# A change to a kernel

A Trainium2 kernel in raw Bass. Each change is traced through the code before it is run; then its result is given, and at the end why.

## The inputs

From the reference program:

~~~python
kernel_name = 'mk_recurrent_d4_jaxref_r8_c0a422'
~~~

The reference program's inputs, by name, type and shape:

~~~text
L0_attn_hidden_states: float32 [2, 1024, 128]
L0_attn_w_q: float32 [32, 128]
L0_attn_w_k: float32 [32, 128]
L0_attn_w_v: float32 [32, 128]
L0_attn_w_o: float32 [128, 32]
L0_attn_gate: float32 [1]
L0_attn_memory: float32 [32, 32]
L0_attn_memory_norm: float32 [32]
L0_ffn_cond: float32 [4, 512, 64]
L0_ffn_mask: float32 [4, 512]
L0_ffn_W_shared: float32 [128, 128]
L0_ffn_W_expert: float32 [128, 128]
L0_ffn_W_gate: float32 [128, 7]
L0_ffn_bias: float32 [128]
L1_attn_W_in: float32 [128, 512]
L1_attn_b_in: float32 [512]
L1_attn_W_xp: float32 [256, 64]
L1_attn_b_xp: float32 [64]
L1_attn_W_dt: float32 [256, 128]
L1_attn_b_dt: float32 [128]
L1_attn_W_out: float32 [256, 128]
L1_attn_b_out: float32 [128]
L1_attn_A_log: float32 [64]
L1_attn_D: float32 [128]
L1_ffn_norm_weight: float32 [128]
L1_ffn_router_w: float32 [8, 128]
L1_ffn_sw1: float32 [128, 512]
L1_ffn_sb1: float32 [512]
L1_ffn_sw2: float32 [512, 128]
L1_ffn_sb2: float32 [128]
L1_ffn_ew1: float32 [8, 128, 512]
L1_ffn_eb1: float32 [8, 512]
L1_ffn_ew2: float32 [8, 512, 128]
L1_ffn_eb2: float32 [8, 128]
L2_attn_w_G: float32 [8, 4, 128]
L2_attn_b_G: float32 [8, 4]
L2_attn_w_K: float32 [8, 64, 128]
L2_attn_w_V: float32 [8, 64, 128]
L2_attn_w_Q: float32 [8, 64, 128]
L2_attn_w_O: float32 [512, 128]
L2_attn_init_K_rec: float32 [4, 32, 64]
L2_attn_init_V_rec: float32 [4, 32, 64]
L2_ffn_W_r: float32 [128, 128]
L2_ffn_W_k: float32 [128, 128]
L2_ffn_W_v: float32 [128, 128]
L2_ffn_mu_r: float32 [128]
L2_ffn_mu_k: float32 [128]
L3_attn_w_qkv: float32 [192, 128]
L3_attn_w_out: float32 [128, 64]
L3_attn_b_out: float32 [128]
L3_ffn_router_w: float32 [16, 128]
L3_ffn_router_bias: float32 [16]
L3_ffn_up_proj: float32 [16, 128, 64]
L3_ffn_gate_proj: float32 [16, 128, 64]
L3_ffn_down_proj: float32 [16, 64, 128]
L3_ffn_sh_gate: float32 [128, 128]
L3_ffn_sh_up: float32 [128, 128]
L3_ffn_sh_down: float32 [128, 128]
~~~

## The kernel

This version passes the check below. Parts that the changes do not touch are left out, as marked.

~~~python
from contextlib import ExitStack
import numpy as np
import concourse.bass as bass
from concourse import mybir
ALU = mybir.AluOpType
ACT = mybir.ActivationFunctionType
AX = mybir.AxisListType
F32 = mybir.dt.float32
BF16 = mybir.dt.bfloat16
U32 = mybir.dt.uint32
B, T, D = 2, 1024, 128
P = 128
GT = 512
G = T // GT
CT = 128
# ... lines 16 to 22 left out
ST = 64
E1, H1 = 8, 512
HJ = H1 // P
# ... lines 26 to 31 stand in the diff
VT_JOBS = [[range(0, 8), range(8, 16), range(16, 17)], [range(17, 25), range(25, 33)]]
ROUTE3_STEPS = [{6: 1, 7: 1, 9: 2, 10: 3}, {0: 3, 1: 4}]
# ... lines 34 to 40 stand in the diff
PACK1 = [("win", 512), ("wdt", 2 * D), ("wxp", 2 * ST), ("wout", 2 * D), ("rw", E1), ("sw1", H1), ("sw2", HJ * D)]
BIAS1 = [("bin", 4), ("bdt", 1), ("bout", 1), ("dskip", 1), ("wn", 1), ("sb1", HJ), ("sb2", 1), ("eb1", E1 * HJ)]
SMALL1 = [("alog", 1), ("bxp", 1)]
PACK2 = [("wg", 32), ("wkv", NH * 128), ("wq", NH * DK), ("wo", 4 * D), ("init", NE * L),
# ... lines 45 to 66 stand in the diff
    return (np.concatenate([c[n].astype(np.float32) for n, _ in CONST], 1),
            np.concatenate([b[n].astype(mybir.dt.np(BF16)) for n, _ in CONSTB], 1))
def columns(pack):
    at, out = 0, {}
# ... lines 71 to 76 left out
        self.sem, self.count, self.reached = sem, 0, reached
    def step(self, *milestone, by=1):
        self.count += by
        if milestone:
            self.reached[milestone] = (self.sem.name, self.count)
        return self.sem, by
def four_layers(nc, known, x_in, cf, cb, p0, s0, p1, b1, s1, eb2, ew1, ew2, p2, bg, p3, wout3, out):
    reached = {}
    with ExitStack() as ctx:
        def sb(name, shape, dt=F32):
            return ctx.enter_context(nc.sbuf_tensor(name, shape, dt))
        sems = {}
        def sem(name):
            sems[name] = ctx.enter_context(nc.semaphore(name))
            return sems[name]
        def at(*milestone):
            name, value = known.get(milestone, ("next_x", 16))
            return sems[name], value
        def packed(tile, pack):
            where, _ = columns(pack)
# ... lines 97 to 114 left out
        K, KB = packed(const, CONST), packed(constb, CONSTB)
        ident = K["ident"]
        center = K["center"]
        mean = K["mean"]
        ones = K["ones"][0:ST]
        causal = K["causal"]
# ... lines 121 to 128 stand in the diff
        flag = sb("flag", [P, 4])
        half0 = sb("half0", [P, 1])
# ... lines 131 to 144 left out
        used, ends = [0], []
        def take(shape, parts=P, dt=F32):
            n = int(np.prod(shape))
            words = n if dt == F32 or dt == U32 else (n + 1) // 2
            v = room[0:parts, used[0]:used[0] + words]
            used[0] += words
            ends.append(used[0])
            if dt != F32:
                v = v.bitcast(dt)
            names = "abcd"[:len(shape)]
            if len(shape) == 1:
                return v
            return v.rearrange(f"p ({' '.join(names)}) -> p {' '.join(names)}", **dict(zip(names, shape)))
        used[0] = 0
# ... lines 159 to 182 left out
        L1_END = used[0]
# ... lines 184 to 202 left out
        used[0] = 0
        abc = take([NE, GB, L + 1])
        spare_a = used[0]
# ... lines 206 to 222 stand in the diff
        xs = take([3, GT])
        spare_d = used[0]
        yt = take([4, GT])
        xk = take([GT])
        of = xk
        used[0] = 0
# ... lines 229 to 239 left out
        used[0] = L1_END
# ... lines 241 to 244 left out
        used[0] = spare_b
# ... lines 246 to 250 left out
        used[0] = spare_a
        p3b = take([2, T])
        pt3 = take([2, C, P])
        ot3 = take([2, C, DK])
# ... lines 255 to 261 stand in the diff
        once_p = Steps(sem("once_tensor"), reached)
        once_v, once_a = Steps(sem("once_vector"), reached), Steps(sem("once_scalar"), reached)
        prog = {(e, l): Steps(sem(f"l{l}_{e}"), reached) for l in range(4)
                for e in ("tensor", "vector", "scalar", "gpsimd")}
        def gs(g):
            return slice(g * GT, (g + 1) * GT)
        def cs(c):
            return slice(c * CT, (c + 1) * CT)
        with nc.Block() as block:
            @block.sync
            def _(sp):
                xv = x_in.rearrange("b p t -> (b p) t")
                for name, pieces in (
# ... lines 275 to 279 left out
                    for dst, src in pieces:
                        sp.dma_start(dst, src).then_inc(ready[name], 16)
                sp.wait_ge(ready["first"], 16 * 5)
            @block.tensor
            def _(pe):
                pe.wait_ge(ready["input"], 16 * 2)
                for g in range(G):
                    nc.tensor.matmul(bank[g][:], center[:], x0[:, gs(g)], start=True, stop=True).then_inc(
                        *once_p.step("first xc", g))
                for g in range(G):
                    pe.wait_ge(*at("first sq", g))
                    nc.tensor.matmul(bank[G + g][:], mean[:], sq[:, g], start=True, stop=True).then_inc(
                        *once_p.step("first var", g))
            @block.gpsimd
            def _(pool):
# ... lines 295 to 300 left out
            def _(dve):
# ... lines 302 to 311 left out
                nc.vector.tensor_scalar(half0[:], W0["bias"], 0.5, None, ALU.mult).then_inc(*v.step())
# ... lines 313 to 341 left out
        with nc.Fori(0, B) as b:
            with nc.Block(no_gpsimd_drain=True) as block:
                rings = {"quick": [0, 1, 2, 3], "slow": [4, 5, 6, 7]}
                turn = {"quick": 0, "slow": 0}
                owner = {}
# ... lines 347 to 355 left out
                def _(sp):
# ... lines 357 to 366 left out
                def _(pe):
                    now = [0]
                    growing = set()
                    def step(*m):
                        growing.discard(m)
                        return prog["tensor", now[0]].step(*m)
                    def fresh(ring, *job):
                        while True:
                            i = rings[ring][turn[ring] % 4]
                            turn[ring] += 1
                            if owner.get(i) not in growing:
# ... lines 378 to 388 stand in the diff
                        pe.wait_ge(*at("x", l, g) if l else (next_x, 16))
                        src = x if l else x0
                        mm(fresh("slow", "xc", l, g)[:], center[:], src[:, gs(g)]).then_inc(*step("xc", l, g))
                    def variance(l, g):
                        pe.wait_ge(*at("sq", l, g))
                        mm(fresh("quick", "var", l, g)[:], mean[:], sq[:, g]).then_inc(*step("var", l, g))
# ... lines 395 to 539 left out
                    def layer2_rec(g):
# ... lines 541 to 548 left out
                        def spread(n):
                            he = n % NH * NE + n // NH
                            mm(fresh("quick", "gb", g, n)[:], sel_he[:, he:he + 1].to_broadcast([96, P]), g3[:]).then_inc(
                                *step("gb", g, n))
                        def project(n):
                            e, h = n // NH, n % NH
                            if h == 0:
                                accs[e] = fresh("slow", "gkv", g, e)
                            pe.wait_ge(*at("xs", g, n))
                            i = mm(accs[e][:], W2["wkv"][:, h * 128:(h + 1) * 128], xs[:, n % 3], start=h == 0,
                                   stop=h == NH - 1)
                            i.then_inc(*step("gkv", g, n))
# ... lines 561 to 571 left out
                    def layer2_att(g):
                        pe.wait_ge(*at("xk", g))
                        mm(fresh("quick", "r2", g)[:], W2["wr"], xr[:]).then_inc(*step("r2", g))
                        mm(fresh("quick", "k2", g)[:], W2["wk"], xk[:]).then_inc(*step("k2", g))
                        for n, blocks in enumerate(VT_JOBS[g]):
                            o = fresh("quick", "vt", g, n)
                            pe.wait_ge(*at("rec", g, NE - 1))
                            for k, blk in enumerate(blocks):
                                src = rec[64:128, blk, 1:L + 1].rearrange("p c e -> p (c e)")
# ... lines 581 to 645 stand in the diff
                            pe.wait_ge(ready["three"], 32)
                        pe.wait_ge(*at("xn", 3, g))
                        o = fresh("quick", "rt3", g)
                        for c in range(C):
                            i = mm(o[:, c * E3:(c + 1) * E3], xg[:, cs(c)], W3["rw"])
                        i.then_inc(*step("rt3", g))
                        yield
                        mm(fresh("quick", "qk3", g)[:], W3["wqk"], xg).then_inc(*step("qk3", g))
# ... lines 654 to 658 left out
                    def layer3(g):
                        xg = xn[3][:, gs(g)]
                        def score(c):
                            n = g * C + c
                            halves = (n + 4) // 4
                            pe.wait_ge(*at("k3", g))
                            for k in range(halves):
                                keys = min(GT, (n + 1) * CT - k * GT)
                                o = fresh("quick", "s3", n, k)
                                last = k == halves - 1
                                i = mm(o[:, 0:keys], q3[:, n * CT:(n + 1) * CT], k3[:, k * GT:k * GT + keys],
                                       stop=not last)
                                if last:
                                    i = mm(o[:, keys - CT:keys], identb[:], above[:], start=False)
                                i.then_inc(*step("s3", n, k))
                        def turned(c):
                            n = g * C + c
                            for k in range((n + 4) // 4):
                                o = fresh("quick", "pt3", n, k)
                                pe.wait_ge(*at("e3", n, k))
                                for j in range(min(4, n + 1 - 4 * k)):
                                    i = nc.tensor.transpose(o[:, cs(j)], p3b[:, n % 2, k * GT + j * CT:
                                                                             k * GT + (j + 1) * CT], ident[:])
                                i.then_inc(*step("pt3", n, k))
# ... lines 683 to 764 left out
                def psum(*job):
                    return bank[known.get(job + ("bank",), 0)]
                @block.scalar
                def _(act):
                    now = [0]
                    def step(*m):
                        return prog["scalar", now[0]].step(*m)
                    def after(*needs):
                        s = prog["scalar", now[0]]
                        if not s.count and now[0]:
                            s = prog["scalar", now[0] - 1]
                        if s.count:
                            act.wait_ge(s.sem, s.count)
                        for m in needs:
                            act.wait_ge(*at(*m))
                    def fn(o, i, f, bias=0.0, scale=1.0, **kw):
                        return nc.scalar.activation(o, i, f, bias=bias, scale=scale, **kw)
# ... lines 782 to 834 left out
                    def layer1(g):
                        def relus(e):
                            for j in range(1, HJ, 2):
# ... lines 838 to 843 left out
                                bias = W1["sb1"][:, j:j + 1] if e == E1 else W1["eb1"][:, e * HJ + j:e * HJ + j + 1]
# ... lines 845 to 850 left out
                        for j in range(4):
                            after(("xr", g, j), *([("tx1", g, j - 2)] if j >= 2 else [("tx1", 0, j + 2)] if g else []))
                            fn(tx[:, j % 2], psum("xr", g, j)[:], ACT.Tanh, scale=0.5,
                               bias=half1[:, j:j + 1]).then_inc(*step("tx", g, j))
# ... lines 855 to 858 left out
                        fn(dab[:], dab[:], ACT.Exp, scale=-1.0).then_inc(*step())
                        after()
                        fn(dab[:], dab[:], ACT.Ln, bias=1.0).then_inc(*step("dab", g))
                        after(("bx", g))
                        fn(bx[:, gs(g)], psum("bx", g)[0:ST], ACT.Identity, bias=S1["bxp"]).then_inc(
                            *step("bx", g, "read"))
                        fn(xd[:], xn[1][:, gs(g)], ACT.Identity, bias=W1["bout"], scale=W1["dskip"]).then_inc(
# ... lines 866 to 870 left out
                        fn(decay[:, gs(g)], psum("md", g)[0:ST], ACT.Exp, scale=neg_a[:]).then_inc(
# ... lines 872 to 876 left out
                        fn(ssum[:], psum("ss", g)[:], ACT.Copy).then_inc(*step("ssum", g))
                        reached[("ss", g, "read")] = reached[("ssum", g)]
                        after(("cbt", g))
                        fn(cbt1[:, g], psum("cbt", g)[0:E1], ACT.Copy).then_inc(*step("cbt_s", g))
# ... lines 881 to 886 left out
                    def gates(g):
                        after(("gt", g), *([("g3", 0)] if g else []))
                        fn(gfm[:, 0], psum("gt", g)[0:32], ACT.Exp, scale=-1.0, bias=neg_bg[:]).then_inc(
                            *step("gt", g, "read"))
                    def layer2_rec(g):
# ... lines 892 to 901 stand in the diff
                            fn(abc[:, e, :, 1:L + 1],
                               psum("ga", g, e)[:].rearrange("p (l c) -> p l c", c=L), ACT.Relu, scale=-1.0,
                               bias=1.0).then_inc(*step("abc", g, e))
                            reached[("ga", g, e, "read")] = reached[("abc", g, e)]
                        def summed(e):
                            after(("gkv", g, e * NH + NH - 1))
                            if e == 0 and g == 0:
                                act.wait_ge(*at("chains"))
                            fn(rec[:, 1 + g * GB:1 + (g + 1) * GB, 1:L + 1, e],
# ... lines 911 to 927 stand in the diff
                        after(("k2", g))
                        fn(kr[:], psum("k2", g)[:], ACT.Relu).then_inc(*step("k2", g, "read"))
# ... lines 930 to 974 stand in the diff
                        fn(k3[:, gs(g)], psum("qk3", g)[DK:P], ACT.Copy).then_inc(*step("k3", g))
# ... lines 976 to 978 left out
                        fn(v3[:, g * C:(g + 1) * C], psum("v3", g)[:, 0:C * DK].rearrange(
                            "p (c k) -> p c k", k=DK), ACT.Copy).then_inc(*step("v3_s", g))
                        reached[("v3", g, "read")] = reached[("v3_s", g)]
                        after(("gdiff3", g))
                        fn(w3s[:, g * C:(g + 1) * C, 1], w3s[:, g * C:(g + 1) * C, 0], ACT.Exp).then_inc(
                            *step("gexp3", g))
                    def layer3(g):
                        def probs(c):
                            n = g * C + c
                            halves = (n + 4) // 4
                            needs = [("mx3", n)]
                            if n >= 2:
                                needs.append(("pt3", n - 2, (n + 2) // 4 - 1))
                            after(*needs)
                            for k in range(halves):
                                keys = min(GT, (n + 1) * CT - k * GT)
                                fn(p3b[:, n % 2, k * GT:k * GT + keys], psum("s3", n, k)[:, 0:keys], ACT.Exp,
                                   bias=sm3[:, n, 0:1], accum_out=sm3[:, n, 1 + k:2 + k]).then_inc(
                                    *step("e3", n, k))
                                reached[("s3", n, k, "read")] = reached[("e3", n, k)]
                        def turned(c):
                            n = g * C + c
                            halves = (n + 4) // 4
                            for k in range(halves):
                                kc = min(4, n + 1 - 4 * k)
                                after(("pt3", n, k), *([("pv3", n - 1, (n + 3) // 4 - 1)] if n else []))
                                fn(pt3[:, k, 0:kc], psum("pt3", n, k)[:, 0:kc * CT].rearrange(
                                    "p (a b) -> p a b", b=CT), ACT.Copy).then_inc(*step("pt3_s", n, k))
# ... lines 1007 to 1013 stand in the diff
                                k = units[i]
                                needs = [("gate3", g, k)]
                                if i >= 2:
                                    needs.append(("hg3", g, units[i - 2]))
                                elif g:
                                    needs.append(("hg3", 0, EP3 - 1))
                                after(*needs)
                                fn(tg3[:, i % 2], psum("gate3", g, k)[:], ACT.Tanh, scale=0.5).then_inc(
                                    *step("tg3", g, k))
                            if i == 2:
                                after(("ct3", g))
                                fn(ct3[:, g], psum("ct3", g)[0:48].bitcast(BF16)[:, 0:GT], ACT.Copy).then_inc(
# ... lines 1026 to 1043 left out
                            if i == len(units):
                                after(("ob3", g))
                                fn(o3[:, g], psum("ob3", g)[0:DK], ACT.Copy).then_inc(*step("o3_s", g))
# ... lines 1047 to 1062 left out
                def _(dve):
                    now = [0]
                    v = nc.vector
                    def step(*m):
                        return prog["vector", now[0]].step(*m)
                    def after(*needs):
                        s = prog["vector", now[0]]
                        if not s.count and now[0]:
                            s = prog["vector", now[0] - 1]
                        if s.count:
                            dve.wait_ge(s.sem, s.count)
                        for m in needs:
                            dve.wait_ge(*at(*m))
# ... lines 1076 to 1342 left out
                    def layer2_rec(g):
                        side = shift(g)
                        for n in range(NE * NH):
# ... lines 1346 to 1360 left out
                            if n % NH == NH - 1 and n // NH >= 1:
                                scan(g, n // NH - 1)
                        scan(g, NE - 1)
                    def scan(g, e):
                        after(("gkv_s", g, e), ("abc", g, e))
                        r = rec[:, 1 + g * GB:1 + (g + 1) * GB].rearrange("p l c e -> p (l c) e")[:, :, e]
# ... lines 1367 to 1407 stand in the diff
                        after(("rt3", g))
                        v.tensor_tensor(lg3[:, cc], psum("rt3", g)[:, 0:C * E3].rearrange("p (c k) -> p c k", k=E3),
                                        W3["rb"].rearrange("p (a k) -> p a k", a=1).to_broadcast([P, C, E3]),
                                        ALU.add).then_inc(*step("rt3", g, "read"))
                        yield
                        top2(g, lg3, top3, idx3, idf3, E3)
# ... lines 1414 to 1420 left out
                        v.reciprocal(w3s[:, cc, 2], w3s[:, cc, 0]).then_inc(*step())
# ... lines 1422 to 1447 left out
                    def layer3(g):
                        def maxima(c):
                            n = g * C + c
                            halves = (n + 4) // 4
                            for k in range(halves):
                                keys = min(GT, (n + 1) * CT - k * GT)
                                after(("s3", n, k))
                                i = v.tensor_reduce(sm3[:, n, (3 if halves == 2 else 0) + k:][:, 0:1],
                                                    psum("s3", n, k)[:, 0:keys], AX.X, ALU.max, negate=True)
                                i.then_inc(*step(*(("mx3", n) if halves == 1 else ())))
                            if halves == 2:
                                after()
                                v.tensor_tensor(sm3[:, n, 0:1], sm3[:, n, 3:4], sm3[:, n, 4:5], ALU.min).then_inc(
                                    *step("mx3", n))
# ... lines 1462 to 1533 left out
                def _(pool):
                    now = [1]
                    def step(*m):
                        return prog["gpsimd", now[0]].step(*m)
                    for g in range(G):
# ... lines 1539 to 1550 left out
                        nc.gpsimd.tensor_tensor(xi[:, 1, gs(g)], xi[:, 1, gs(g)], sr[:, 1], ALU.mult).then_inc(
                            *step("z", g))
# ... lines 1553 to 1563 stand in the diff
                    nc.sync.sem_clear(s)
            nc.all_engine_barrier()
    return reached
def kernel(**inputs):
# ... lines 1568 to 1572 left out
    def col(v, p=P):
# ... lines 1574 to 1577 left out
        return np.concatenate(pieces, axis=1)
# ... lines 1579 to 1611 left out
    def build(known):
        nc = bacc.Bacc("TRN2", target_bir_lowering=False, num_devices=1)
        args = [nc.dram_tensor(k, v.shape, mybir.dt.from_np(v.dtype), kind="ExternalInput").ap() for k, v in given.items()]
        args.append(nc.dram_tensor("out_x", (B, P, T), F32, kind="ExternalOutput").ap())
        return nc, four_layers(nc, known, *args)
    _, known = build({})
    nc, _ = build(known)
    r = run(nc, [given], core_ids=[0])
    return np.ascontiguousarray(r.results[0]["out_x"].transpose(0, 2, 1))
~~~

## The check

Each version is built for the chip and then run in the instruction-level simulator with its race detector on. The run must end, and the outputs must be finite and agree with the reference within bounds. A version can fail by a data race, a semaphore race, a deadlock, NaN or inf, wrong values, a read of memory that it has not written, or a refusal by the build. The simulator fills memory that was never written with NaN and refuses most reads of bytes that still belong to an earlier tile.

## Change 1, to the kernel above

~~~diff
--- before.py
+++ after.py
@@ -26,6 +26,7 @@
 NH, NE, L, DK = 8, 4, 32, 64
 NB = T // L
 GB = GT // L
+MB = GB // 2
 E3, H3 = 16, 64
 EP3 = E3 // 2
 NEG = -1e30
@@ -34,7 +35,7 @@
 NORM0, VAR0 = {0: 0, 3: 1}, {5: 0, 6: 1}
 LAG = 0
 HID_UNDER = 4096
-ROOM = 24200
+ROOM = 25000
 PACK0 = [("wqk", 2 * DM), ("wkvg", KVG), ("wsh", D), ("wex", D), ("bias", 1), ("mnorm", DM),
          ("gate", 1)]
 SMALL0 = [("mem", DM + 1), ("wo", D)]
@@ -45,22 +46,20 @@
          ("wr", D), ("wk", D), ("wv", D), ("mur", 1), ("muk", 1)]
 PACK3 = [("wqk", 2 * DK), ("wv", DK), ("bout", 1), ("rw", E3), ("rb", E3), ("gate", E3 * H3), ("up", E3 * H3),
          ("down", EP3 * D), ("shg", D), ("shu", D), ("shd", D)]
-CONST = [("ident", P), ("center", P), ("mean", P), ("causal", P), ("ones", P), ("iota", E3)]
-CONSTB = [("ident", P), ("above", P), ("sel_q", P), ("cage", NE * 2 * L), ("sel_p", EP3 * P), ("sel_e", NE),
-          ("sel_he", NH * NE)]
+CONST = [("ident", P), ("center", P), ("mean", P), ("causal", P), ("ones", P), ("iota", E3), ("older", L * NE),
+         ("older_t", L), ("newer_t", L)]
+CONSTB = [("ident", P), ("above", P), ("sel_p", EP3 * P), ("sel_e", NE), ("sel_he", NH * NE)]
 def constants():
     k = np.arange(P)
     eye = np.eye(P, dtype=np.float32)
     c = dict(ident=eye, center=eye - np.float32(1 / D), mean=np.full((P, P), 1 / D, np.float32),
              causal=(k[:, None] <= k[None]).astype(np.float32), ones=np.ones((P, P), np.float32),
              iota=np.repeat(np.arange(E3, dtype=np.float32)[None], P, 0))
-    q, key = np.arange(L), np.arange(2 * L)
-    cage = np.zeros((P, 2 * L), np.float32)
-    cage[:L] = np.where((key[None] > q[:, None]) & (key[None] <= q[:, None] + L), 0, NEG)
+    c["older"] = (k[None] // NE > k[:, None] % L).astype(np.float32)
+    c["older_t"] = (k[:, None] // NE > np.arange(L)[None]).astype(np.float32)
+    c["newer_t"] = 1 - c["older_t"]
     col = np.arange(P)
     b = dict(ident=eye, above=np.where(k[None] > k[:, None], np.float32(NEG), np.float32(0)),
-             sel_q=(k[:, None] == col[None] % L).astype(np.float32),
-             cage=np.repeat(cage, NE, 1),
              sel_p=(k[:, None, None] % 16 == 2 * np.arange(EP3)[None, :, None] + col[None, None] // H3).reshape(P, -1),
              sel_e=k[:, None] % NE == np.arange(NE)[None],
              sel_he=k[:, None] % 32 == np.arange(32)[None])
@@ -121,8 +120,8 @@
         iota8 = K["iota"]
         identb = KB["ident"]
         above = KB["above"]
-        sel_q = KB["sel_q"][0:L]
-        cage = KB["cage"][0:L]
+        older = K["older"].bitcast(U32)
+        older_t, newer_t = K["older_t"], K["newer_t"]
         sel_p = KB["sel_p"][0:48].rearrange("p (a b) -> p a b", b=P)
         sel_e = KB["sel_e"][0:96]
         sel_he = KB["sel_he"][0:96]
@@ -206,17 +205,19 @@
         rec = take([NB + 1, L + 1, NE])
         vt = take([NB + 1, DK])
         spare_b = used[0]
-        qf = take([GB, NH, L], DK)
-        prob = take([4, 2, 4 * 2 * L])
-        pt = take([3, GT])
-        smx = take([4, 6])
+        qf = take([GB, NH // 2, L])
+        krep = take([GB + 1, L * NE])
+        prob = take([3, 4, L * NE])
+        raw = take([2, 4, P])
+        pt0 = take([2, 4, P])
+        pt1 = take([2, 4, P])
+        smx = take([4, 12])
         spare_c = used[0]
         dx = take([GT])
         xr = take([GT])
         kr = dx
         tr = take([GT])
-        assert used[0] <= L1_END
-        used[0] = L1_END
+        used[0] = max(used[0], L1_END)
         gfm = take([2, GT], 32)
         gb = take([2, GT], 32, BF16)
         g3 = take([GT], 96, BF16)
@@ -255,7 +256,8 @@
         o3 = take([2, GT], DK)
         assert used[0] <= spare_b, (used[0], spare_b)
         assert max(ends) <= ROOM, ends
-        bank = [ctx.enter_context(nc.psum_tensor(f"bank{i}", [P, GT], F32)) for i in range(8)]
+        banks = ctx.enter_context(nc.psum_tensor("bank", [P, 8, GT], F32))
+        bank = [banks[:, i] for i in range(8)]
         ready = {n: sem(f"loaded_{n}") for n in ("input", "first", "one", "experts", "two", "three")}
         next_x, stores = sem("next_x"), sem("stores")
         once = Steps(sem("once"), reached)
@@ -378,11 +380,22 @@
                                 break
                         if job[0] in ("ff", "s", "o3"):
                             growing.add(job)
-                        if i in owner:
-                            pe.wait_ge(*at(*owner[i], "read"))
+                        emptied(i)
                         owner[i] = job
                         reached[job + ("bank",)] = i
                         return bank[i]
+                    def emptied(i):
+                        if i in owner:
+                            pe.wait_ge(*at(*owner[i], "read"))
+                    def fresh_pair(*job):
+                        turn["quick"] += turn["quick"] % 2
+                        i = rings["quick"][turn["quick"] % 4]
+                        turn["quick"] += 2
+                        for k in (i, i + 1):
+                            emptied(k)
+                            owner[k] = job
+                        reached[job + ("bank",)] = i
+                        return bank[i], bank[i + 1]
                     def mm(o, lhsT, rhs, start=True, stop=True):
                         return nc.tensor.matmul(o, lhsT, rhs, start=start, stop=stop, skip_group_check=True)
                     def norm(l, g):
@@ -581,65 +594,67 @@
                                 i = nc.tensor.transpose(o[:, k * DK:(k + 1) * DK], src, ident[64:128, 64:128])
                             i.then_inc(*step("vt", g, n))
                         pv_bank = {}
-                        def score(l):
-                            lb = g * GB + l
-                            o = fresh("quick", "s2", g, l)
-                            mm(o[:].rearrange("p (a b) -> p a b", a=2), sel_q[:],
-                               cage[:].rearrange("p (a b) -> p a b", a=1).to_broadcast([L, 2, NE * 2 * L]), stop=False)
-                            if l == 0:
+                        def score(m):
+                            o = fresh_pair("s2", g, m)
+                            if m == 0:
                                 pe.wait_ge(*at("qf", g, 3))
-                            for hg in range(2):
-                                i = mm(o[:, hg * 256:hg * 256 + 256],
-                                       qf[:, l, 4 * hg:4 * hg + 4].rearrange("p h q -> p (h q)"),
-                                       rec[0:64, lb:lb + 2, 1:L + 1].rearrange("p b c e -> p b (c e)"),
-                                       start=False, stop=hg == 1)
-                            i.then_inc(*step("s2", g, l))
-                        def turned(l):
-                            o = fresh("quick", "pt", g, l)
-                            pe.wait_ge(*at("prob", g, l))
-                            for blk in range(2):
-                                for hg in range(2):
-                                    k = (blk * 2 + hg) * P
-                                    i = nc.tensor.transpose(o[:, k:k + P], prob[:, l % 4, hg, blk * P:(blk + 1) * P],
-                                                            ident[:])
-                            i.then_inc(*step("pt", g, l))
-                        def value(l):
-                            if l % 2 == 0:
-                                pv_bank[0] = fresh("slow", "pv", g, l // 2)
-                                if l == 0:
+                                pe.wait_ge(*at("krep", g, NE - 1))
+                            for li in range(2):
+                                l = 2 * m + li
+                                lb = g * GB + l
+                                mm(o[0][:, li * 256:li * 256 + 256], qf[0:64, l].rearrange("p j q -> p (j q)"),
+                                   rec[0:64, lb:lb + 2, 1:L + 1].rearrange("p b c e -> p b (c e)"))
+                                i = mm(o[1][:, li * 256:li * 256 + 256], qf[64:128, l].rearrange("p j q -> p (j q)"),
+                                       krep[64:128, l:l + 2].rearrange("p b k -> p (b k)"))
+                            i.then_inc(*step("s2", g, m))
+                        def turned(m):
+                            o = fresh("slow", "pt", g, m)
+                            pe.wait_ge(*at("prob", g, m))
+                            for k in range(4):
+                                i = nc.tensor.transpose(o[:, k * P:(k + 1) * P], prob[:, m % 3, k], ident[:])
+                            i.then_inc(*step("pt", g, m))
+                        def value(m):
+                            if m % 2 == 0:
+                                pv_bank[0] = fresh("slow", "pv", g, m // 2)
+                                if m == 0:
                                     pe.wait_ge(*at("vt_s", g, len(VT_JOBS[g]) - 1))
-                            o = pv_bank[0][0:DK, (l % 2) * 256:(l % 2) * 256 + 256]
-                            pe.wait_ge(*at("pt_s", g, l))
-                            for blk in range(2):
-                                i = mm(o, vt[:, g * GB + l + blk], pt[:, l % 3, blk * 256:(blk + 1) * 256],
-                                       start=blk == 0, stop=blk == 1)
-                            i.then_inc(*step("pv", g, l))
+                            pe.wait_ge(*at("pt0", g, m))
+                            pe.wait_ge(*at("pt1", g, m))
+                            for li in range(2):
+                                lb = g * GB + 2 * m + li
+                                cols = slice((m % 2) * 256 + li * P, (m % 2) * 256 + (li + 1) * P)
+                                for blk, keys in enumerate((pt0, pt1)):
+                                    for par in range(2):
+                                        i = mm(pv_bank[0][par * 64:par * 64 + 64, cols], vt[:, lb + blk],
+                                               keys[:, m % 2, par * 2 + li], start=blk == 0, stop=blk == 1)
+                            i.then_inc(*step("pv", g, m))
                         def project(half):
                             if half == 0:
                                 pv_bank[1] = fresh("slow", "s", 2, g)
                             t = slice(half * GT // 2, (half + 1) * GT // 2)
-                            pe.wait_ge(*at("yt", g, 4 * half + 3))
+                            pe.wait_ge(*at("yt", g, 2 * half + 1))
                             for j in range(4):
                                 i = mm(pv_bank[1][:, t], W2["wo"][:, cs(j)], yt[:, j, t], start=j == 0, stop=j == 3)
                             i.then_inc(*(step("s", 2, g) if half else step()))
                         entry = entry3(0)
-                        for l in range(GB + 7):
-                            if l == 2:
+                        for m in range(MB + 4):
+                            if m == 1:
                                 o = fresh("slow", "v2", g)
                                 pe.wait_ge(*at("kr", g))
                                 mm(o[:], W2["wv"], kr[:]).then_inc(*step("v2", g))
-                            if l == 6 and g == 0:
+                            if m == 3 and g == 0:
                                 gates(1)
-                            if l >= 6 and g == 1:
+                            if m >= 3 and g == 1:
                                 next(entry, None)
-                            if l < GB:
-                                score(l)
-                            if 3 <= l < GB + 3:
-                                turned(l - 3)
-                            if 5 <= l < GB + 5:
-                                value(l - 5)
-                            if l == 15 or l == GB + 6:
-                                project(l // 18)
+                            if m < MB:
+                                score(m)
+                            if 3 <= m < MB + 3:
+                                turned(m - 3)
+                            if 4 <= m:
+                                value(m - 4)
+                            if m == MB + 1:
+                                project(0)
+                        project(1)
                     def entry3(g):
                         xg = xn[3][:, gs(g)]
                         if g == 0:
@@ -892,10 +907,9 @@
                         if g == 0:
                             after(("x", 2, 1))
                         def query(j):
-                            after(("q2", g, j), *([("s2", 0, GB - 1)] if g else []))
-                            for half in range(2):
-                                fn(qf[:, :, 2 * j + half], psum("q2", g, j)[half * 64:half * 64 + 64].rearrange(
-                                    "p (l q) -> p l q", q=L), ACT.Copy, scale=DK ** -0.5).then_inc(*step("qf", g, j))
+                            after(("q2", g, j), *([("s2", 0, MB - 1)] if g else []))
+                            fn(qf[:, :, j], psum("q2", g, j)[:].rearrange("p (l q) -> p l q", q=L), ACT.Copy,
+                               scale=DK ** -0.5).then_inc(*step("qf", g, j))
                             reached[("q2", g, j, "read")] = reached[("qf", g, j)]
                         def decays(e):
                             after(("ga", g, e), *([("rec", 0, NE - 1)] if g else []))
@@ -911,17 +925,31 @@
                                psum("gkv", g, e)[:].rearrange("p (l c) -> p l c", c=L), ACT.Copy).then_inc(
                                 *step("gkv_s", g, e))
                             reached[("gkv", g, e, "read")] = reached[("gkv_s", g, e)]
+                        def again(e):
+                            after(("rec", g, e), *([("s2", 0, MB - 1)] if g else []))
+                            fn(krep[64:128, 1:GB + 1].rearrange("p b (c e) -> p b c e", e=NE)[:, :, :, e],
+                               rec[0:64, 1 + g * GB:1 + (g + 1) * GB, 1:L + 1, e], ACT.Copy).then_inc(
+                                *step("krep", g, e))
+                        def first_block():
+                            after(*([("s2", 0, MB - 1)] if g else []))
+                            fn(krep[64:128, 0].rearrange("p (c e) -> p c e", e=NE), rec[0:64, g * GB, 1:L + 1],
+                               ACT.Copy).then_inc(*step())
                         coming = (2, 1) if g == 0 else (3, 0)
                         for i in range(4):
                             decays(i)
                             if i == 3:
                                 summed(0)
                             query(i)
+                        first_block()
                         square(*coming)
                         summed(1)
                         rsqrt(*coming)
                         summed(2)
+                        again(0)
                         summed(3)
+                        again(1)
+                        again(2)
+                        again(3)
                     def layer2_att(g):
                         after(("r2", g))
                         fn(tr[:], psum("r2", g)[:], ACT.Tanh, scale=0.5).then_inc(*step("r2", g, "read"))
@@ -930,45 +958,49 @@
                         after()
                         fn(kr[:], kr[:], ACT.Square).then_inc(*step("kr", g))
                         for n, blocks in enumerate(VT_JOBS[g]):
-                            after(("vt", g, n), *([("pv", 0, GB - 1)] if g else []))
+                            after(("vt", g, n), *([("pv", 0, MB - 1)] if g else []))
                             k = len(blocks)
                             fn(vt[:, blocks[0]:blocks[0] + k], psum("vt", g, n)[:, 0:k * DK].rearrange(
                                 "p (a b) -> p a b", b=DK), ACT.Copy).then_inc(*step("vt_s", g, n))
                             reached[("vt", g, n, "read")] = reached[("vt_s", g, n)]
-                        def probs(l):
-                            needs = [("mx2", g, l)]
-                            if l >= 4:
-                                needs.append(("pt", g, l - 4))
+                        def probs(m):
+                            needs = [("mx2", g, m)]
+                            if m >= 3:
+                                needs.append(("pt", g, m - 3))
                             elif g == 1:
-                                needs.append(("pt", 0, GB - 1))
+                                needs.append(("pt", 0, MB - 1))
                             after(*needs)
-                            for hg in range(2):
-                                fn(prob[:, l % 4, hg], psum("s2", g, l)[:, hg * 256:hg * 256 + 256], ACT.Exp,
-                                   bias=smx[:, l % 4, hg:hg + 1],
-                                   accum_out=smx[:, l % 4, 2 + hg:3 + hg]).then_inc(*step("e2", g, l))
-                            reached[("s2", g, l, "read")] = reached[("e2", g, l)]
-                        def turned(l):
-                            needs = [("pt", g, l)]
-                            if l >= 3:
-                                needs.append(("pv", g, l - 3))
+                            i = known.get(("s2", g, m, "bank"), 0)
+                            for par in range(2):
+                                for li in range(2):
+                                    k = par * 2 + li
+                                    fn(prob[:, m % 3, k], bank[i + par][:, li * 256 + P:li * 256 + 2 * P], ACT.Exp,
+                                       bias=smx[:, m % 4, k:k + 1],
+                                       accum_out=smx[:, m % 4, 4 + k:5 + k]).then_inc(*step("e2", g, m))
+                            reached[("s2", g, m, "read")] = reached[("e2", g, m)]
+                        def turned(m):
+                            needs = [("pt", g, m)]
+                            if m >= 2:
+                                needs += [("pt0", g, m - 2), ("pt1", g, m - 2)]
                             elif g == 1:
-                                needs.append(("pv", 0, GB - 1))
+                                needs += [("pt0", 0, MB + m - 2), ("pt1", 0, MB + m - 2)]
                             after(*needs)
-                            fn(pt[:, l % 3], psum("pt", g, l)[:], ACT.Copy).then_inc(*step("pt_s", g, l))
-                            reached[("pt", g, l, "read")] = reached[("pt_s", g, l)]
+                            fn(raw[:, m % 2], psum("pt", g, m)[:].rearrange("p (k q) -> p k q", q=P), ACT.Copy).then_inc(
+                                *step("raw", g, m))
+                            reached[("pt", g, m, "read")] = reached[("raw", g, m)]
                         ahead = entry3(0)
-                        for l in range(GB + 3):
-                            if l == 6:
+                        for m in range(MB + 3):
+                            if m == 3:
                                 after(("of", g), *([("x", 3, 0)] if g else []))
                                 fn(tz[:], of[:], ACT.Tanh, scale=0.25).then_inc(*step("tz", 2, g))
-                            if l == 7 and g == 0:
+                            if m == 4 and g == 0:
                                 gates(1)
-                            if l >= 7 and g == 1:
+                            if m >= 4 and g == 1:
                                 next(ahead, None)
-                            if l < GB:
-                                probs(l)
-                            if l >= 3:
-                                turned(l - 3)
+                            if m < MB:
+                                probs(m)
+                            if m >= 3:
+                                turned(m - 3)
                     def entry3(g):
                         after(("qk3", g), *([("gkv", 1, NE * NH - 1)] if g == 0 else []))
                         fn(q3[:, gs(g)], psum("qk3", g)[0:DK], ACT.Copy, scale=DK ** -0.5).then_inc(*step())
@@ -1007,7 +1039,7 @@
                                 reached[("pt3", n, k, "read")] = reached[("pt3_s", n, k)]
                         units = [EP3] + list(range(EP3))
                         if g == 0:
-                            after(("pv", 1, GB - 1))
+                            after(("pv", 1, MB - 1))
                         ahead = entry3(1)
                         for i in range(len(units) + 2):
                             if i < len(units):
@@ -1367,41 +1399,59 @@
                         a = abc[:, e].rearrange("p l c -> p (l c)")
                         v.tensor_tensor_scan(r, a, r, 0.0, ALU.mult, ALU.add).then_inc(*step("rec", g, e))
                     def layer2_att(g):
-                        def maxima(l):
-                            needs = [("s2", g, l)]
+                        def maxima(m):
+                            after(("s2", g, m))
+                            i = known.get(("s2", g, m, "bank"), 0)
+                            both = banks[:, i:i + 2].rearrange("p a (l b k) -> p (a l) b k", l=2, b=2)
+                            v.copy_predicated(both[:, :, 1], older.rearrange("p (a k) -> p a k", a=1).to_broadcast(
+                                [P, 4, L * NE]), both[:, :, 0]).then_inc(*step())
+                            after()
+                            v.tensor_reduce(smx[:, m % 4, 0:4], both[:, :, 1], AX.X, ALU.max, negate=True).then_inc(
+                                *step("mx2", g, m))
+                        def sums(m):
+                            needs = [("e2", g, m)]
+                            if m >= 4:
+                                needs.append(("prob", g, m - 4))
+                            elif g:
+                                needs.append(("prob", 0, MB + m - 4))
                             after(*needs)
-                            v.tensor_reduce(smx[:, l % 4, 0:2], psum("s2", g, l)[:].rearrange(
-                                "p (a b) -> p a b", a=2), AX.X, ALU.max, negate=True).then_inc(*step("mx2", g, l))
-                        def sums(l):
-                            needs = [("e2", g, l)]
-                            if l >= 4:
-                                needs.append(("prob", g, l - 4))
+                            v.reciprocal(smx[:, m % 4, 8:12], smx[:, m % 4, 4:8]).then_inc(*step("rc2", g, m))
+                        def newer(m):
+                            needs = [("raw", g, m)]
+                            if m >= 2:
+                                needs.append(("pv", g, m - 2))
                             elif g:
-                                needs.append(("prob", 0, GB + l - 4))
+                                needs.append(("pv", 0, MB - 1))
                             after(*needs)
-                            v.reciprocal(smx[:, l % 4, 4:6], smx[:, l % 4, 2:4]).then_inc(*step("rc2", g, l))
-                        def out_rows(l2):
-                            after(("pv", g, 2 * l2 + 1), *([("s", 2, 0)] if g else []))
-                            src = psum("pv", g, l2)[0:DK].rearrange("p (l h a q) -> p h a l q", l=2, h=4, a=2)
-                            t = slice(2 * l2 * L, 2 * (l2 + 1) * L)
-                            for half in range(2):
-                                v.tensor_copy(yt[half * 64:half * 64 + 64, :, t].rearrange("p h (l q) -> p h l q", q=L),
-                                              src[:, :, half]).then_inc(*step("yt", g, l2))
-                            reached[("pv", g, l2, "read")] = reached[("yt", g, l2)]
+                            v.tensor_tensor(pt1[:, m % 2].rearrange("p k (j q) -> p (k j) q", q=L),
+                                            raw[:, m % 2].rearrange("p k (j q) -> p (k j) q", q=L),
+                                            newer_t.rearrange("p (a q) -> p a q", a=1).to_broadcast([P, 16, L]),
+                                            ALU.mult).then_inc(*step("pt1", g, m))
+                        def out_rows(n):
+                            after(("pv", g, 2 * n + 1), *([("s", 2, 0)] if g else []))
+                            t = slice(n * 4 * L, (n + 1) * 4 * L)
+                            v.tensor_copy(yt[:, :, t].rearrange("p j (l q) -> p j l q", q=L),
+                                          psum("pv", g, n)[:].rearrange("p (l j q) -> p j l q", l=4, j=4)).then_inc(
+                                *step("yt", g, n))
+                            reached[("pv", g, n, "read")] = reached[("yt", g, n)]
                         side, ahead = mixed(g), route3(0) if g else gates(1)
                         if g:
                             dve.wait_ge(ready["three"], 32)
-                        for l in range(GB + 7):
-                            if l >= 8 if g == 0 else l in (6, 7) or l >= 10:
+                        for m in range(MB + 5):
+                            if m in (3, 4) or m >= 6 if g else m >= 4:
                                 next(ahead, None)
-                            if l < GB:
-                                maxima(l)
-                            if 4 <= l <= 8:
+                            if m < MB:
+                                maxima(m)
+                            if 2 <= m <= 4:
                                 next(side, None)
-                            if 1 <= l < GB + 1:
-                                sums(l - 1)
-                            if l >= 7 and l % 2 == 1 and (l - 7) // 2 < GB // 2:
-                                out_rows((l - 7) // 2)
+                            if 1 <= m < MB + 1:
+                                sums(m - 1)
+                            if 3 <= m < MB + 3:
+                                newer(m - 3)
+                            if m >= 6 and m % 2 == 0:
+                                out_rows((m - 6) // 2)
+                        for _ in ahead:
+                            pass
                         finish(2, g, hz[:], 0.25)
                     def route3(g):
                         cc = slice(g * C, (g + 1) * C)
@@ -1553,11 +1603,20 @@
                         reached[("zp", g)] = reached[("z", g)]
                     now[0] = 2
                     for g in range(G):
-                        for l in range(GB):
-                            pool.wait_ge(*at("rc2", g, l))
-                            nc.gpsimd.tensor_tensor(prob[:, l % 4], prob[:, l % 4],
-                                                    smx[:, l % 4, 4:6].rearrange("p (a b) -> p a b", b=1).to_broadcast(
-                                                        [P, 2, 4 * 2 * L]), ALU.mult).then_inc(*step("prob", g, l))
+                        for m in range(MB + 3):
+                            if m < MB:
+                                pool.wait_ge(*at("rc2", g, m))
+                                nc.gpsimd.tensor_tensor(prob[:, m % 3], prob[:, m % 3],
+                                                        smx[:, m % 4, 8:12].rearrange("p (a b) -> p a b", b=1).to_broadcast(
+                                                            [P, 4, L * NE]), ALU.mult).then_inc(*step("prob", g, m))
+                            if m >= 3:
+                                n = m - 3
+                                pool.wait_ge(*at("raw", g, n))
+                                if n >= 2 or g:
+                                    pool.wait_ge(*(at("pv", g, n - 2) if n >= 2 else at("pv", 0, MB - 1)))
+                                nc.gpsimd.tensor_tensor(pt0[:, n % 2].rearrange("p k (j q) -> p (k j) q", q=L),
+                                                        raw[:, n % 2].rearrange("p k (j q) -> p (k j) q", q=L), older_t.rearrange("p (a q) -> p a q", a=1).to_broadcast(
+                                    [P, 16, L]), ALU.mult).then_inc(*step("pt0", g, n))
             nc.all_engine_barrier()
             for name, s in sems.items():
                 if not name.startswith(("once", "loaded")):
~~~

### Trace

1. The diff in order.
   - `MB = GB // 2` = 8. `ROOM` grows from 24200 to 25000.
   - Constants: `sel_q` and `cage` leave; `older`, `older_t` and `newer_t` arrive.
   - Layout: `qf` uses 128 partitions; `krep`, `raw`, `pt0` and `pt1` are new; `prob` and `smx` are reshaped; the `L1_END` assert becomes a `max`.
   - PSUM: one `banks` tensor of [128, 8, 512].
   - PE: `emptied`, `fresh_pair`, new `score`, `turned`, `value` and `project`, and a loop over m.
   - ACT: `query`, `again`, `first_block`, `probs`, `turned`, loop counts, and a layer 3 wait.
   - DVE: `copy_predicated` with max, `sums`, `newer`, `out_rows`, loop counts.
   - Pool: scales `prob`, then forms `pt0`.

2. Is the masking the same function? The old cage kept key > q and key <= q + 32 over two blocks of 32. In the older block that is c > q, in the newer c <= q. `older` is `k // NE > p % L`, and score rows are (j q) with q fastest, so p % 32 = q. `copy_predicated` puts older scores into the newer half where c > q, leaving exactly the 128 allowed scores. After the transpose, key = partition: `older_t` selects with `vt[:, lb]`, `newer_t` with `vt[:, lb + 1]`. The masks are complementary, so the function is preserved.

3. Are the new operands legal? `copy_predicated` reads its mask from SBUF and its data from PSUM. The Trainium skill's page on PSUM allows VectorE one tensor input from PSUM, and 4-byte writes; both hold. `both` is [128, 4, 2, 128] with strides 256 and 128, inside banks i and i+1. Pool operands are all SBUF. `krep[64:128]` and `qf[64:128]` both start at 64, a legal row group. The two row groups write `o[0]` and `o[1]`, which are different banks.

4. Does `start` in `value` clear a live group? For li=0 the order is blk 0 par 0, blk 0 par 1, blk 1 par 0, blk 1 par 1. par 0 writes partitions 0-63, par 1 writes 64-127. The page "PSUM — Partial Sum Buffer" limits the clear to the bank and the written quadrants, so the two open groups are independent. The li=1 starts clear bits only of finished groups, whose data stays.

5. Head order. `query` leaves head 2j+half at partition half*64, column j. `par` reads the same half, and `out_rows` copies (l j q) to `yt[:, j]` at par*64. The old code put head 2h+a at `yt[a*64, h]`. They agree. Columns (m%2)*256 + li*128 + j*32 + q match l=4, j=4.

6. Who writes `krep`? Index 0 comes from `rec` block g*GB, indices 1 to 16 from the blocks of this g. `score` pairs `krep[l:l+2]` with `rec[lb:lb+2]`, lb = g*16 + l. `first_block` runs after `summed(0)`, whose wait on `chains` precedes it; for g=1 `decays` waited for `("rec", 0, NE - 1)`. The line that fills `rec` block 0 is left out. PE waits `("krep", g, NE - 1)` at m=0, and the overwrite for g=1 waits `("s2", 0, 7)`. `again(0)` needs `scan(g, 0)` at n=15, which needs `summed(0)`; `scan(1)` needs `summed(1)`, also earlier. No cycle.

7. Layout in words. abc 2112, rec to 6468, vt to 8580; then qf 10628, krep 12804, prob 14340, raw 15364, pt0 16388, pt1 17412, smx 17460, dx 17972, xr 18484, tr 18996. From gfm to xk takes 1024+512+256+1536+2048+512 = 5888. 18996+5888 = 24884, below 25000. The old ceiling 24200 means `L1_END` is at most 18312, so `tr` now lies above it, where a later `used[0] = L1_END` starts other tiles. Could these destroy `tr` or `xr`? The takes are left out. ACT's printed layer 3 writes in this phase start with `entry3(0)` at m=4, behind the wait on `of` at m=3 and behind `r2`. If `of` is the last reader of `tr`, the order holds; that line is not printed. The whole SBUF sum cannot be formed; growth is 3200 bytes in `room`, while the constant columns balance (768 bytes added and removed).

8. Slots. `smx` m%4: `maxima(m)` follows `sums(m-2)`, hence `e2(m-4)`; `reciprocal` waits `prob(m-4)`. `prob` m%3: ACT waits `pt(m-3)`. `raw` m%2: ACT waits `pt0` and `pt1` of m-2. `pt0` and `pt1`: Pool and DVE wait `pv(m-2)`. At g=1 the first waits name 4..7 for `prob`, `("pt", 0, 7)`, 6 and 7 for `pt0`/`pt1`, and `("pv", 0, 7)`. All covered.

9. Quick ring. `fresh_pair` rounds to (0,1) or (2,3). `emptied` waits for `e2` of the old owner, set by the fourth exp; the exps wait `mx2`, so DVE's accesses are covered too. At g=1, m=3, `rt3` takes one bank and the pair reuses that of s2(2), needing e2(2), which depends on nothing later. At g=0, m=4 the pair may need `("gt", 1, "read")`, given by ACT `gates(1)` at m=4 before `probs(4)`. No cycle.

10. Slow ring A to D: v2 A, pt0 B, pt1 C, pv0 D, pt2 A, pt3 B, pv1 C, pt4 D. PE m=7 waits yt(0), made by DVE m=6 from pv(1), which PE issued at m=5. Then pt5 A, pv2 B, pt6 C (yt(1), DVE m=8, needing pv(3) from PE m=7), `s` D, pt7 A, pv3 B (yt(2), DVE m=10, needing pv(5) from m=9). Pool's pt0(3) comes after prob(6), whose rc2 is DVE m=7; that needs s2(7), issued before `value(3)`. Last: `out_rows(3)` at DVE m=12 feeds `project(1)` through yt(3). `project(0)` waits yt(1), columns 0 to 255. The chain ends.

11. Does ACT's wait on `of` at m=3 lock? With `of` made by DVE at m=2 or 3 it cannot. Made only in a third step at m=4, at g=1, it could: `maxima(4)` needs s2(4), needing e2(3), behind `of`. `mixed` and its number of steps are left out; five calls became three, undrained. This stays open. `gates` and `route3` are drained by `for _ in ahead`.

12. Weighing. Every printed handoff closes. The riskiest new access is the reuse of paired banks by PE after DVE's in-place PSUM write, closed by `reached[("s2", g, m, "read")] = reached[("e2", g, m)]` and the `mx2` wait before it. Remaining doubts are the unseen `mixed` steps and the tiles at `L1_END`; neither is a shown fault. The forecast is that the version passes.

Verdict before the run: it passes the check (chance of passing: 73 in 100).

### Result

The version passed the check. It also gave the right result on a Trainium2 chip.

## Why change 1 passed

A near version failed with a data race:

~~~text
PsumBankConflict: PSUM bank conflict (core 0): Activation READ(bank) and the earlier DVE READ(bank) both use PSUM bank 5, partitions 0-31, and nothing orders them: the earlier instruction is DVE instruction #309 and engine Activation is only synchronized with DVE instructions through #307.
Prior Instruction I-3641 : DVE TensorTensor wait:S[l2_tensor]>=86 out=[dt.float32@arena_set+15364:[[24200, 128], [1, 512]]] in=[dt.float32@bank_set+2560:[[4096, 128], [1, 512]], dt.float32@const_set+816:[[848, 128], [0, 16], [1, 32]]] op=AluOpType.mult  update:S[l2_vector]++1
[cut]
~~~

From that version to this one (the hunks that bear on the fault; 2 others are left out):

~~~diff
--- before.py
+++ after.py
@@ -209,4 +209,5 @@
         krep = take([GB + 1, L * NE])
         prob = take([3, 4, L * NE])
+        raw = take([2, 4, P])
         pt0 = take([2, 4, P])
         pt1 = take([2, 4, P])
@@ -983,10 +982,11 @@
                             needs = [("pt", g, m)]
                             if m >= 2:
-                                needs.append(("pv", g, m - 2))
+                                needs += [("pt0", g, m - 2), ("pt1", g, m - 2)]
                             elif g == 1:
-                                needs.append(("pv", 0, MB - 1))
+                                needs += [("pt0", 0, MB + m - 2), ("pt1", 0, MB + m - 2)]
                             after(*needs)
-                            fn(pt0[:, m % 2], psum("pt", g, m)[:].rearrange("p (k q) -> p k q", q=P), ACT.Copy).then_inc(
-                                *step("pt", g, m, "copied"))
+                            fn(raw[:, m % 2], psum("pt", g, m)[:].rearrange("p (k q) -> p k q", q=P), ACT.Copy).then_inc(
+                                *step("raw", g, m))
+                            reached[("pt", g, m, "read")] = reached[("raw", g, m)]
                         ahead = entry3(0)
                         for m in range(MB + 3):
@@ -1418,5 +1418,5 @@
                             v.reciprocal(smx[:, m % 4, 8:12], smx[:, m % 4, 4:8]).then_inc(*step("rc2", g, m))
                         def newer(m):
-                            needs = [("pt", g, m)]
+                            needs = [("raw", g, m)]
                             if m >= 2:
                                 needs.append(("pv", g, m - 2))
@@ -1425,8 +1425,7 @@
                             after(*needs)
                             v.tensor_tensor(pt1[:, m % 2].rearrange("p k (j q) -> p (k j) q", q=L),
-                                            psum("pt", g, m)[:].rearrange("p (k q) -> p k q", q=L),
+                                            raw[:, m % 2].rearrange("p k (j q) -> p (k j) q", q=L),
                                             newer_t.rearrange("p (a q) -> p a q", a=1).to_broadcast([P, 16, L]),
                                             ALU.mult).then_inc(*step("pt1", g, m))
-                            reached[("pt", g, m, "read")] = reached[("pt1", g, m)]
                         def out_rows(n):
                             after(("pv", g, 2 * n + 1), *([("s", 2, 0)] if g else []))
@@ -1613,7 +1612,9 @@
                             if m >= 3:
                                 n = m - 3
-                                pool.wait_ge(*at("pt", g, n, "copied"))
-                                old = pt0[:, n % 2].rearrange("p k (j q) -> p (k j) q", q=L)
-                                nc.gpsimd.tensor_tensor(old, old, older_t.rearrange("p (a q) -> p a q", a=1).to_broadcast(
+                                pool.wait_ge(*at("raw", g, n))
+                                if n >= 2 or g:
+                                    pool.wait_ge(*(at("pv", g, n - 2) if n >= 2 else at("pv", 0, MB - 1)))
+                                nc.gpsimd.tensor_tensor(pt0[:, n % 2].rearrange("p k (j q) -> p (k j) q", q=L),
+                                                        raw[:, n % 2].rearrange("p k (j q) -> p (k j) q", q=L), older_t.rearrange("p (a q) -> p a q", a=1).to_broadcast(
                                     [P, 16, L]), ALU.mult).then_inc(*step("pt0", g, n))
             nc.all_engine_barrier()
~~~

Each `("pt", g, m)` bank is filled by four TensorE transposes, and both the older and the newer half need its contents. In this version one engine reads the bank: `fn(raw[:, m % 2], psum("pt", g, m)[:]...` on ScalarE. Its count serves as the release, `reached[("pt", g, m, "read")] = reached[("raw", g, m)]`. VectorE's `newer` and Pool then wait for `("raw", g, m)` and read SBUF.

In the near version, VectorE's multiply read `psum("pt", g, m)` itself. The message prints that instruction: I-3641 reads `bank_set+2560`, which is 5 × 512, bank 5, and multiplies by the mask at `const_set+816`, `newer_t`. The conflicting Activation read is not printed; it is likely the copy into `pt0` of the same job. Both waited for `("pt", g, m)` and neither for the other, so the message finds ScalarE synchronized with VectorE only through #307 while the read is #309.

The message supplies the deciding rule, and the Trainium skill's PSUM page agrees: two engines on one bank and quadrant collide, reads against reads included. The `s2` pair also has two readers, but `probs` waits for `("mx2", g, m)`, which follows VectorE's last access. The check and the chip run both passed.

The trace in hindsight. The forecast was right. Step 8 comes nearest to deciding it: the waits it lists on `pt0`, `pt1` and `pv` protect the slots of the new handoff. Step 9 orders the two readers of the `s2` banks through `mx2`. No step asks how many engines read a `pt` bank, which is where the near version broke; step 12 named the paired score banks as riskiest instead. Recounted, the printed takes up to `xk` end at 24884 words and the slow ring order holds. Steps 6, 7 and 11 rested on left-out lines: the fill of `rec` block 0, the takes at `L1_END` and the steps of `mixed`. For the tested inputs the run settles these doubts: no deadlock at `of`, and no overwrite that spoiled the result.

To carry over. When a PSUM result gains a second consumer on another engine, check that the two engines' reads are ordered with each other, since a shared wait on the producer does not order them. Here one engine copies the bank to SBUF and the others wait for that copy.
